# A change to a kernel

A Trainium2 kernel in raw Bass. Each change is traced through the code before it is run; then its result is given, and at the end why.

## The inputs

From the reference program:

~~~python
kernel_name = 'mk_decoder_preln_d1_seqx_r4_8a4c88'
~~~

The reference program's inputs, by name, type and shape:

~~~text
x: float32 [4, 1024, 256]
ctx_1024: float32 [4, 154, 256]
L0_attn_W_in: float32 [256, 1024]
L0_attn_conv_w: float32 [512, 4]
L0_attn_conv_b: float32 [512]
L0_attn_W_x: float32 [512, 32]
L0_attn_W_dt: float32 [512, 512]
L0_attn_b_dt: float32 [512]
L0_attn_A_log: float32 [512, 16]
L0_attn_D: float32 [512]
L0_attn_W_out: float32 [512, 256]
L0_xattn_hW: float32 [256, 256]
L0_xattn_hb: float32 [256]
L0_xattn_cW: float32 [256, 256]
L0_xattn_cb: float32 [256]
L0_xattn_qW: float32 [256, 256]
L0_xattn_qb: float32 [256]
L0_xattn_kW: float32 [256, 256]
L0_xattn_kb: float32 [256]
L0_xattn_vW: float32 [256, 256]
L0_xattn_vb: float32 [256]
L0_xattn_oW: float32 [256, 256]
L0_xattn_ob: float32 [256]
L0_ffn_norm_weight: float32 [256]
L0_ffn_gate_weight: bfloat16 [8, 256]
L0_ffn_gate_bias: bfloat16 [8]
L0_ffn_mlp1_weight: bfloat16 [8, 512, 256]
L0_ffn_mlp1_bias: bfloat16 [8, 512]
L0_ffn_mlp2_weight: bfloat16 [8, 256, 256]
L0_ffn_mlp2_bias: bfloat16 [8, 256]
~~~

## The kernel

This version passes the check below. Parts that the changes do not touch are left out, as marked.

~~~python
from contextlib import ExitStack
import concourse.bass as bass
from concourse import mybir
F32 = mybir.dt.float32
BF16 = mybir.dt.bfloat16
U32 = mybir.dt.uint32
ACT = mybir.ActivationFunctionType
ALU = mybir.AluOpType
AX_X = mybir.AxisListType.X
P = 128
HALF = 512
EPS = 1e-5
# ... lines 13 to 15 left out
def decoder_layer(nc, t, out):
    B, S, D = t["x"].shape
    DI = t["W_dt"].shape[0]
    N = t["A_log"].shape[1]
    KTAPS = t["conv_w"].shape[1]
# ... lines 21 to 23 left out
    LK = t["ctxT"].shape[1] // B
    DK, CT, TT = D // P, DI // P, S // P
    NH = S // HALF
    TH = TT // NH
    KEYS = LK // 2
    ALLK = B * LK
    assert NH == 2 and DK == 2 and I == 2 * P and LK % 2 == 0 and KEYS <= P and E * NH == N
    bd = nc.dram_tensor("b_rows", (B * N, S), F32, kind="Internal").ap()
    combd = nc.dram_tensor("combine_rows", (B * E, S), F32, kind="Internal").ap()
# ... lines 33 to 39 stand in the diff
    out_rows = out.rearrange("b s d -> (b s) d")
    with ExitStack() as ctx:
        def sb(name, shape, dt=F32):
            return ctx.enter_context(nc.sbuf_tensor(name, shape, dt))
        def sem(name):
            return ctx.enter_context(nc.semaphore(name))
        w_in = sb("w_in", [P, DK, 2 * DI])
        w_dt = sb("w_dt", [P, CT, DI])
        w_out = sb("w_out", [P, CT, D])
        w_x = sb("w_x", [P, CT, 2 * N])
        conv_w = sb("conv_w_sb", [P, CT, KTAPS])
        chan = sb("chan", [P, 3, CT])
# ... lines 52 to 72 left out
        xc = sb("xc", [P, CT, S])
# ... lines 74 to 81 left out
        work = sb("work", [P, 10240])
# ... lines 83 to 92 left out
        slots = [work[:, i * S:(i + 1) * S] for i in range(6)]
# ... lines 94 to 96 left out
        ex_sets = [[work[:, at + i * NH * HALF:at + (i + 1) * NH * HALF].rearrange("p (j t) -> p j t", j=2)
                    for i in range(4)] for at in (6144, 0)]
        gate_t = work[:, 6144:7168].rearrange("p (j t) -> p j t", j=2)
        gated_a = [work[:, at:at + NH * HALF].rearrange("p (j t) -> p j t", j=2) for at in (7168, 8192)]
        evicted = work[:, 9216:10240].rearrange("p (e t) -> p e t", e=2)
        b_bcs = [b_bc[:, :, :].rearrange("p c t -> p (c t)"), w_out[:, :, :].rearrange("p k n -> p (k n)")]
        xp = dtu[:, :, :].rearrange("p a s -> p (a s)")[:, 0:2 * (PAD + S)].rearrange("p (r s) -> p r s", r=2)
        soft = work[:, 0:CT * NH * HALF].rearrange("p (r t) -> p r t", r=CT * NH)
        QUARTERS = 4
# ... lines 106 to 117 stand in the diff
        assert TT * LK + LK <= 2048
        probsT = work[:, 2048:4096].rearrange("p (k t) -> p k t", k=2)
        square = work[:, 4096:5120].bitcast(BF16).rearrange("p (a d) -> p a d", a=TT)
        nf = work[:, 5120:6144].bitcast(BF16).rearrange("p (a d) -> p a d", a=TT)
        o = [6144]
        def small(*shape):
# ... lines 124 to 128 left out
            return work[:, o[0] - n:o[0]].rearrange(
# ... lines 130 to 182 left out
        w_early = sem("w_early")
# ... lines 184 to 188 left out
        act_scaled = sem("act_scaled")
        dve_scaled = sem("dve_scaled")
# ... lines 191 to 194 left out
        key_bias_loaded = sem("key_bias_loaded")
# ... lines 196 to 202 stand in the diff
        b_stored = sem("b_stored")
# ... lines 204 to 213 left out
        mm_ready = sem("mm_ready")
# ... lines 215 to 221 stand in the diff
        soft_ready = sem("soft_ready")
# ... lines 223 to 245 left out
        aw_ready = sem("aw_ready")
# ... lines 247 to 253 stand in the diff
        z_loaded = [sem("z_loaded0"), sem("z_loaded1")]
# ... lines 255 to 265 left out
        halves = range(NH)
        def x_jobs(tiles):
# ... lines 268 to 340 left out
        def wait_apart(eng, sem, value):
            eng.wait_ge(sem, value)
            eng.sem_inc(passed, 1)
# ... lines 344 to 389 left out
        def _(sp):
            def load_x(b, dst, loaded):
                for c in halves:
                    sp.dma_start(dst[:, c * TH:(c + 1) * TH, :],
                                 x_rows[bass.ds(b * S + c * HALF, HALF), :].rearrange("(a p) d -> p a d", p=P)
# ... lines 395 to 397 left out
            sp.dma_start(conv_w[:, :, :], t["conv_w"].rearrange("(k p) n -> p k n", p=P)).then_inc(w_first, 16)
# ... lines 399 to 405 stand in the diff
            sp.dma_start(w2_raw.rearrange("p (e k f) -> p e k f", e=E, k=2),
# ... lines 407 to 410 left out
            sp.dma_start(bias2_raw[32:32 + E, :], t["mlp2_b"]).then_inc(w_late, 16)
# ... lines 412 to 419 stand in the diff
                             bd[bass.ds(state(b, hf, it, par), 1), :].partition_broadcast(P)
                             ).then_inc(b_loaded[par], 16)
            def phases(ph):
                r, b = ph.c_row, ph.a_row
                if r is not None:
                    sp.dma_start(kq[:, :, :], kqd[bass.ds(r * P, P), :].rearrange("p (k f) -> p k f", k=DK)
# ... lines 426 to 433 stand in the diff
                    load_x(b, xn_a, x_in)
                if r is not None:
                    ph.wait_taken(sp, ("Y", CT - 1, NH - 1))
                    sp.dma_start(key_bias.rearrange("p (o f) -> p o f", o=1),
                                 k_rowd[bass.ds(r, 1), :].partition_broadcast(P)).then_inc(key_bias_loaded, 16)
                if r is not None:
                    ph.wait_taken(sp, ("V", TT - 1, 0))
                    sp.dma_start(x2d[bass.ds(r * S, S), :].rearrange("(a p) d -> p a d", p=P),
# ... lines 442 to 453 left out
                if r is not None:
                    ph.wait_taken(sp, ("CT", 0, NH - 1))
                    sp.dma_start(combd[bass.ds(r * E, E), :], rows[32:32 + E, :]).then_inc(comb_stored, 16)
                    wait_apart(sp, comb_stored, r * 16 + 16)
            def loop(b, bp):
                def load_res(hf):
                    wait_apart(sp, out_stored, (bp * 2 + hf) * 16 + STORE_CREDIT)
                    sp.dma_start(res[:, :, :],
                                 x2d[bass.ds(bp * S + hf * HALF, HALF), :].rearrange("(a p) d -> p a d", p=P)
                                 ).then_inc(res_loaded, 16)
                def store_out(hf):
                    wait_apart(sp, out_ready, bp * 2 + hf + 1)
                    sp.dma_start(out_rows[bass.ds(bp * S + hf * HALF, HALF), :].rearrange("(a p) d -> p a d", p=P),
# ... lines 467 to 469 left out
                def store_z(hf, it):
                    wait_apart(sp, z_kept, z_job(b, hf, it) + 1)
                    sp.dma_start(zd[:, :, bass.ds(it * P + hf * HALF, P)], z_kept_in[bp is not None]
# ... lines 473 to 479 stand in the diff
                        sp.dma_start(soft[:, c * CT:(c + 1) * CT, :], zd[:, :, c * HALF:(c + 1) * HALF]
# ... lines 481 to 530 left out
        def _(pool):
# ... lines 532 to 546 left out
            def norm_scale(n, row, c):
                tiles = slice(c * TH, (c + 1) * TH)
                pool.wait_ge(ve_ready[n], row * NH + c + 1)
                pool.tensor_tensor(rstd[:, tiles], ve[:, tiles], minus_half[:, tiles], ALU.pow
                                   ).then_inc(rstd_ready[n], 1)
            def phases(ph):
# ... lines 553 to 560 left out
                if b is not None:
                    ph.wait_mm(pool, ("T2" if r is not None else "T", DK - 1, NH - 1))
# ... lines 563 to 568 left out
                if b is not None:
                    pool.wait_ge(b_loaded[0], b * (2 * ITS) * 16 + 16)
                    for i, job in enumerate(steps):
                        _, d, c = job
                        cols = slice(c * HALF, (c + 1) * HALF)
                        if i < LAST_STEP:
                            ph.wait_taken(pool, job)
                            pool.tensor_tensor(dtu[:, d, cols], dt[:, d, cols], xc[:, d, cols],
                                               ALU.mult).then_inc(dtu_ready[0], 1)
# ... lines 578 to 582 left out
            def state_product(w, par, d):
                pool.wait_ge(hT_ready, (w - 1) * TT + HT_READY_CREDIT)
                pool.tensor_tensor(slot(par, d), dtu[:, d, :], b_bcs[par], ALU.mult).then_inc(dbu_ready, 1)
            def loop(b, bp):
                def weigh(hf, it, par):
# ... lines 588 to 590 left out
                    pool.tensor_tensor(ex_a, ex_a, wbc[:, 1 - par:2 - par, :].broadcast_to([P, 2, HALF]),
                                       ALU.mult).then_inc(aw_ready, 1)
                def add_evicted(hf, it, par):
                    for e in range(EVICTED):
                        pool.wait_ge(evict_ready, (state(b, hf, it, par) - 1) * EVICTED + e + 1)
                        pool.tensor_tensor(stage[:, e, :], stage[:, e, :], evicted[:, e, :],
                                           ALU.add).then_inc(evict_added, 1)
# ... lines 598 to 614 left out
                ph = phase_after(b)
# ... lines 616 to 621 stand in the diff
            over_rows(pool, phases, loop)
        @block.scalar
        def _(act):
# ... lines 625 to 627 left out
            for dst, name in ((qwT, "qWT"), (cwT, "cWT"), (kwT, "kWT"), (vwT, "vWT"), (owT, "oWT")):
                act.dma_start(dst, t[name].rearrange("(k p) f -> p k f", p=P)).then_inc(w_fold, 16)
# ... lines 630 to 635 left out
            for i, name in enumerate(("qb", "cb", "kb", "vb")):
                act.dma_start(fbias[:, i, :], t[name].rearrange("(k p) -> p k", p=P),
# ... lines 638 to 648 stand in the diff
                    what, k, c = fold_jobs[i]
                    bank = ps[:, FOLD_BANKS[i % 2], :]
                    keys = slice(c * KCH, (c + 1) * KCH)
                    act.wait_ge(fold_ready, i + 1)
                    if what == "WQH":
                        act.activation(wqh[:, k, :], bank[:, 0:D], ACT.Copy)
                        last = act.activation(bq[:, k, :], bank[:, D:D + 1], ACT.Identity, bias=fbias[:, 0, k:k + 1])
                    elif what in "ckv":
                        dst = cT[:, k, keys] if what == "c" else kT[k][:, keys]
                        last = act.activation(dst, bank[:, 0:KCH], ACT.Identity,
                                              bias=fbias[:, 1 + "ckv".index(what), k:k + 1])
                    elif what == "KQ":
                        for i in range(B // 2):
                            last = act.activation(kq_all[c * (B // 2) + i][:, k * LK:(k + 1) * LK],
                                                  bank[:, i * LK:(i + 1) * LK], ACT.Copy)
                    elif what == "KROW":
                        last = act.activation(k_row[:, keys], bank[0:1, 0:KCH], ACT.Copy)
                    elif what == "WQO":
                        last = act.activation(w_qo[:, k, :], bank[:, 0:D], ACT.Copy)
                    elif what == "OROW":
                        last = act.activation(o_row[0:1, :], bank[0:1, 0:D], ACT.Copy)
                    else:
                        last = act.activation(vo_all[k // 4][:, k % 4 * D:(k % 4 + 1) * D], bank[0:KEYS, 0:D], ACT.Copy)
                    last.then_inc(fold_kept, 1)
            def phases(ph):
                r, b = ph.c_row, ph.a_row
                def conv_in(d):
                    for c in halves:
# ... lines 677 to 695 stand in the diff
                def experts_in(c):
                    for _, k, _ in tiles_of("N", c):
                        ph.wait_mm(act, ("N", k, c))
                        act.activation(nfT[:, k, c * HALF:(c + 1) * HALF],
                                       ph.bank(("N", k, c)).bitcast(BF16)[:, 0:HALF], ACT.Copy
                                       ).then_inc(act_freed, 1)
                def keep_normed(kind, dst, c):
                    for job in tiles_of(kind, c):
                        ph.wait_mm(act, job)
                        act.activation(dst[:, job[1], c * HALF:(c + 1) * HALF], ph.bank(job), ACT.Copy
                                       ).then_inc(act_freed, 1)
                def score_exps(c):
                    act.wait_ge(negm_ready, r * NH + c + 1)
                    for job in tiles_of("Q", c):
                        a = job[1]
# ... lines 711 to 717 stand in the diff
                    conv_in(1)
                if r is not None:
                    for c in halves:
                        keep_normed("T2", xcT, c)
                        if b is None:
# ... lines 723 to 734 stand in the diff
                            act.activation(probsT[0:KEYS, job[1], c * HALF:(c + 1) * HALF],
# ... lines 736 to 742 stand in the diff
                    act.activation(bc_sb, ph.bank(("B", 0, 0))[:, 0:QUARTER], ACT.Copy).then_inc(act_freed, 1)
# ... lines 744 to 761 left out
                if r is not None:
                    act.wait_ge(gap_ready, r + 1)
                    act.activation(tw[:, 1, :], tw[:, 0, :], ACT.Exp).then_inc(gap_exp, 1)
                if b is not None:
                    soft_exps(4)
                if r is not None:
                    for c in halves:
                        ph.wait_mm(act, ("CT", 0, c))
                        act.activation(rows[32:32 + E, c * HALF:(c + 1) * HALF], ph.bank(("CT", 0, c))[0:E, :],
                                       ACT.Copy).then_inc(act_freed, 1)
                if b is not None:
# ... lines 773 to 776 left out
                    opening_decay(2)
# ... lines 778 to 783 stand in the diff
                    if r is not None:
# ... lines 785 to 787 left out
            def decay(b, alone, hf, it, par, d, opening=False, back=1):
                wait_apart(act, scan_done, state(b, hf, it, par) * CT + (d + 1 - (2 if alone or opening else back))
                           + SCAN_CREDIT)
                act.activation(decay_in(d, alone, opening), dt[:, d, :], ACT.Exp,
                               scale=a_neg[:, bass.ds(it * 2 + (d * N + hf * (N // 2) + par), 1)]
                               ).then_inc(exp_ready, 1)
# ... lines 794 to 800 stand in the diff
                    wait_apart(act, evict_added, w * EVICTED + EVICTED)
                    for e in range(EVICTED):
                        wait_apart(act, hT_ready, w * TT + (e + 1 + HT_READY_CREDIT))
                        act.activation(evicted[:, e, :], ps[:, e % HT_BANKS, :], ACT.Copy,
                                       scale=c_tok[:, e, bass.ds(n, 1)]).then_inc(evict_ready, 1)
                def gate_chain(hf, it, par, j):
                    s = state(bp, hf, it, par)
                    bank = ps[:, GATE_BANK, :]
                    def relu():
                        wait_apart(act, p1_ready, s * 4 + (j * 2 + 1))
                        act.activation(bank, bank, ACT.Relu, scale=-1.0,
                                       bias=bias1[:, bass.ds(it * 8 + (par * 4 + j), 1)]).then_inc(both_gate, 1)
                    def tanh_neg():
                        wait_apart(act, both_gate, s * 2 + (j + 1))
                        act.activation(gate_t[:, j, :], bank, ACT.Tanh, scale=-ALPHA / 2, bias=shift[:, 1:2]
# ... lines 816 to 819 left out
                def keep_z(hf, it):
                    n = z_job(b, hf, it)
                    wait_apart(act, z_stored, n * 16 + Z_CREDIT)
# ... lines 823 to 833 stand in the diff
                    col = 4 * E - 1 if turning else it * 8 + (par * 4 - 1)
                    wait_apart(act, p1_ready, state(bp, hf, it, par) * 4)
                    act.activation(bank, bank, ACT.Relu, scale=-1.0, bias=bias1[:, bass.ds(col, 1)]
                                   ).then_inc(both_linear, 1)
                def linear_in(hf, it, par, j):
                    bank = ps[:, LINEAR_BANK, :]
                    wait_apart(act, p1_ready, state(bp, hf, it, par) * 4 + (j * 2 + 2))
                    act.activation(bank, bank, ACT.Relu, scale=-1.0,
                                   bias=bias1[:, bass.ds(it * 8 + (par * 4 + 2 + j), 1)]).then_inc(both_linear, 1)
                def clip(n):
                    bank = ps[:, LINEAR_BANK, :]
                    wait_apart(act, both_linear, n)
                    act.activation(bank, bank, ACT.Relu, scale=-1.0, bias=shift[:, 2:3]).then_inc(both_clipped, 1)
# ... lines 847 to 892 left out
                def expert_only(hf, it, par):
# ... lines 894 to 897 left out
                    for j in range(2):
# ... lines 899 to 906 left out
                        act.activation(ex_l[:, j, :], ps[:, LINEAR_BANK, :], ACT.Relu, scale=-1.0,
                                       bias=bias1[:, bass.ds(col + (2 + j), 1)]).then_inc(l_ready, 1)
                    wait_apart(act, g_ready, n * 2 + 3)
                    act.activation(ex_t, ex_g, ACT.Tanh, scale=-ALPHA / 2, bias=shift[:, 1:2]
# ... lines 911 to 917 left out
                if bp is None:
# ... lines 919 to 930 stand in the diff
                                  res[:, :, :]).then_inc(out_stored, 16)
            over_rows(act, phases, loop)
        @block.vector
        def _(dve):
            links = {"a": 0, "c": 0}
            LINKS_A, LINKS_C = 4, 19
            def link(ph, kind, ins):
                row, per_row = (ph.a_row, LINKS_A) if kind == "a" else (ph.c_row, LINKS_C)
                n = links[kind] % per_row + 1
                links[kind] += 1
                ins.then_inc(chain[kind], 1)
                wait_apart(dve, chain[kind], row * per_row + n)
# ... lines 943 to 949 left out
            def norm_stats(ph, n, src, c):
                kind, row = ("a", ph.a_row) if n == 0 else ("c", ph.c_row)
                tiles = range(c * TH, (c + 1) * TH)
# ... lines 953 to 962 left out
            def norm_apply(ph, n, src, dst, done, c):
                dve.wait_ge(rstd_ready[n], (ph.a_row if n == 0 else ph.c_row) * NH + c + 1)
                for a in range(c * TH, (c + 1) * TH):
                    dve.tensor_scalar(dst[:, a, :], src[:, a, :], mv[:, a, 0:1], rstd[:, a:a + 1],
                                      ALU.subtract, ALU.mult).then_inc(done, 1)
            def phases(ph):
                r, b = ph.c_row, ph.a_row
                def convolve(d):
                    ph.wait_mm(dve, ("X", d, NH - 1))
                    ph.wait_taken(dve, ("X", d, NH - 1))
                    if d == 0:
                        dve.wait_ge(pad_ready, b + 1)
                    v, base = xc[:, d, :], b * CT * KTAPS + d * KTAPS
                    dve.tensor_scalar(v, xp[:, d % 2, 0:S], conv_w[:, d, 0:1], chan[:, 0, d:d + 1],
                                      ALU.mult, ALU.add).then_inc(conv_done, 1)
                    for k in range(1, KTAPS):
# ... lines 979 to 988 stand in the diff
                    dve.tensor_scalar(soft[:, i, :], ph.bank(steps[i]), chan[:, 1, d:d + 1], STEP_CAP,
                                      ALU.add, ALU.min).then_inc(cap_ready, 1)
                def step(i):
                    _, d, c = steps[i]
                    dve.wait_ge(soft_ready, b * CT * NH + i + 1)
                    dve.scalar_tensor_tensor(dt[:, d, c * HALF:(c + 1) * HALF], ph.bank(steps[i]),
                                             chan[:, 1, d:d + 1], soft[:, i, :],
                                             ALU.add, ALU.max).then_inc(dve_freed, 1)
                def add_to_stream(kind, c):
                    for job in tiles_of(kind, c):
                        a = job[1]
                        ph.wait_mm(dve, job)
                        dve.tensor_tensor(xt[:, a, :], xt[:, a, :], ph.bank(job)[:, 0:D], ALU.add
                                          ).then_inc(dve_freed, 1)
                    ph.wait_taken(dve, tiles_of(kind, c)[-1])
                def score_max(c):
                    tiles = slice(c * TH, (c + 1) * TH)
                    dve.wait_ge(key_bias_loaded, r * 16 + 16)
                    for job in tiles_of("Q", c):
# ... lines 1008 to 1010 left out
                        dve.tensor_tensor_reduce(probs[:, a, :], ph.bank(job)[:, 0:LK], key_bias, 1.0, -3.0e38,
                                                 ALU.add, ALU.max, mx[:, a:a + 1]).then_inc(dve_freed, 1)
# ... lines 1013 to 1015 left out
                def mean_square(c):
                    tiles = slice(c * TH, (c + 1) * TH)
# ... lines 1018 to 1020 left out
                def expert_input(c):
                    dve.wait_ge(rstd_ready[3], r * NH + c + 1)
                    for a in range(c * TH, (c + 1) * TH):
                        dve.scalar_tensor_tensor(nf[:, a, :], xc16[:, a, :], rstd[:, a:a + 1], norm_w[:, :],
                                                 ALU.mult, ALU.mult).then_inc(nf_ready, 1)
# ... lines 1026 to 1038 left out
                        score_max(0)
                    norm_apply(ph, 1, xt, xn_c, xn_c_ready, 1)
# ... lines 1041 to 1054 stand in the diff
                    for c in halves:
                        tiles = slice(c * TH, (c + 1) * TH)
                        dve.wait_ge(exp_probs, r * TT + (c + 1) * TH)
                        link(ph, "c", dve.reciprocal(rinv[:, tiles], rsum[:, tiles]))
                        for a in range(TT)[tiles]:
                            dve.tensor_scalar(probs[:, a, :], probs[:, a, :], rinv[:, a:a + 1], None, ALU.mult
                                              ).then_inc(probs_ready, 1)
# ... lines 1062 to 1069 stand in the diff
                    add_to_stream("V", 1)
                    norm_apply(ph, 2, xt, xc16, x16_ready, 0)
# ... lines 1072 to 1074 left out
                if b is not None:
                    if r is None:
                        dve.wait_ge(w_late, 7 * 16)
                        dve.tensor_scalar(w2[:, :], w2_raw, -0.5, None, ALU.mult).then_inc(dve_scaled, 1)
# ... lines 1079 to 1085 stand in the diff
                                                                               )[:, :, :, N:2 * N]
                                    ).then_inc(dve_freed, 1)
# ... lines 1088 to 1105 left out
                if b is not None:
# ... lines 1107 to 1117 left out
                    for i in (6, 7):
                        step(i)
# ... lines 1120 to 1125 stand in the diff
                        opening_scan(d)
                    wait_apart(dve, y_zeroed, b + 1)
            def scan(w, par, d, decays):
# ... lines 1129 to 1131 left out
                dve.tensor_tensor_scan(h, decays, h, 0.0, ALU.mult, ALU.add).then_inc(scan_done, 1)
            def route(ph):
                r = ph.c_row
                ph.wait_mm(dve, ("G", 0, 0))
                dve.tensor_tensor(lg16[:, :, :], ph.bank(("G", 0, 0))[:, 0:TT * E].rearrange("p (a e) -> p a e", e=E),
                                  gate_b[:, :, :].broadcast_to([P, TT, E]), ALU.add).then_inc(dve_freed, 1)
# ... lines 1138 to 1160 left out
                dve.tensor_tensor(comb[:, :, :], eq[:, 0, :, :], eq[:, 1, :, :], ALU.add).then_inc(comb_ready, 1)
            def loop(b, bp):
                def accumulate(hf, it, par, a):
# ... lines 1164 to 1166 left out
                    dve.scalar_tensor_tensor(stage[:, a, :], ps[:, a % HT_BANKS, :], c_tok[:, a, bass.ds(n, 1)],
                                             stage[:, a, :], ALU.mult, ALU.add).then_inc(hT_used, 1)
                def finalize(hf, part):
# ... lines 1170 to 1181 left out
                    elif part == 2:
                        dve.wait_ge(mix_taken, bp * 2 + hf + 2)
                        dve.scalar_tensor_tensor(mix[:, :], mix[:, :], 1.0, flat16, ALU.mult, ALU.add
                                                 ).then_inc(mix_added, 1)
                    elif part == 3:
                        dve.wait_ge(mix_added, bp * 2 + hf + 1)
                        dve.scalar_tensor_tensor(flat[:, first_half], mix[:, first_half], 1.0, flat[:, first_half],
                                                 ALU.mult, ALU.add)
# ... lines 1190 to 1201 stand in the diff
                        job = ("Y", d, c)
                        ph.wait_mm(dve, job)
                        dve.scalar_tensor_tensor(xc[:, d, cols], xc[:, d, cols], chan[:, 2, d:d + 1],
                                                 ph.bank(job), ALU.mult, ALU.add).then_inc(dve_freed, 1)
                def gated_product(ph, c):
# ... lines 1207 to 1212 stand in the diff
                    wait_apart(dve, both_neg, s * 2 + j + 1)
                    dve.scalar_tensor_tensor(gate_t[:, j, :], gate_t[:, j, :], 1.0, ps[:, GATE_BANK, :],
                                             ALU.add, ALU.mult).then_inc(both_u, 1)
                def linear_product(s, par, j):
# ... lines 1217 to 1220 left out
                    dve.scalar_tensor_tensor(gated_a[par][:, j, :], ps[:, LINEAR_BANK, :], 1.0 - LIMIT,
                                             gate_t[:, j, :], ALU.add, ALU.mult).then_inc(both_a, 1)
# ... lines 1223 to 1259 left out
                def expert_only(hf, it, par, first):
# ... lines 1261 to 1270 left out
                    dve.tensor_scalar(ex_l, ex_l, 2 * LIMIT, -1.0, ALU.min, ALU.mult).then_inc(lin_ready, 1)
                    wait_apart(dve, neg_ready, n + 1)
                    dve.scalar_tensor_tensor(ex_t, ex_t, 1.0, ex_g, ALU.add, ALU.mult).then_inc(u_ready, 1)
# ... lines 1274 to 1276 left out
                    dve.scalar_tensor_tensor(ex_a, ex_l, 1.0 + LIMIT, ex_t, ALU.add, ALU.mult
# ... lines 1278 to 1280 left out
                    dve.tensor_tensor(ex_a, ex_a, wbc[:, par:par + 1, :].broadcast_to([P, 2, HALF]),
                                      ALU.mult).then_inc(aw_ready, 1)
# ... lines 1283 to 1286 left out
                    turns(dve, expert_only)
# ... lines 1288 to 1299 stand in the diff
                    gated_product(ph, 0)
# ... lines 1301 to 1307 stand in the diff
                    for part in range(2 if b is not None else 0, 5):
# ... lines 1309 to 1312 left out
        def _(pe):
            pe.sem_inc(p2_ready, EX_CREDIT)
            pe.sem_inc(hT_ready, HT_READY_CREDIT)
            def fold(first, last_one):
# ... lines 1317 to 1319 left out
                for i in range(first, min(last_one, len(fold_jobs))):
                    what, k, c = fold_jobs[i]
                    bank = ps[:, FOLD_BANKS[i % 2], :]
                    cols = slice(k * P, (k + 1) * P)
# ... lines 1324 to 1340 left out
                    for n, (left, right) in enumerate(pairs):
                        dst = bank[0:left.shape[1], 0:right.shape[1]]
# ... lines 1343 to 1355 left out
            def phases(ph):
# ... lines 1357 to 1359 left out
                for job in ph.jobs:
                    if job[0] == "Y":
                        continue
                    {"O": job_o, "T": job_t, "X": job_x, "T2": job_t2, "Q": job_q,
                     "PT": job_pt, "V": job_v, "B": job_b, "C": job_c, "S": job_s, "N": job_n, "G": job_g,
# ... lines 1365 to 1374 left out
                transposes(ph, job, stage, ident)
# ... lines 1376 to 1383 stand in the diff
                for count in gated:
                    pe.wait_ge(count, r * CT + (a // TH + 1) * (CT // 2))
                product(ph.bank(job)[:, 0:D], [(xc[:, d, a * P:(a + 1) * P], w_out[:, d, :])
# ... lines 1387 to 1390 left out
            def job_x(ph, r, b, job):
# ... lines 1392 to 1396 left out
                product(ph.bank(job), [(w_in[:, k, d * P:(d + 1) * P], xnT[:, k, c * HALF:(c + 1) * HALF])
# ... lines 1398 to 1401 left out
            def job_q(ph, r, b, job):
# ... lines 1403 to 1406 left out
                dst = ph.bank(job)[:, 0:LK]
                product(dst, [(xcT[:, k, a * P:(a + 1) * P], kq[:, k, :]) for k in range(DK)]).then_inc(mm_ready, 1)
# ... lines 1409 to 1416 left out
            def job_v(ph, r, b, job):
# ... lines 1418 to 1420 left out
                tok = slice(a * P, (a + 1) * P)
                dst = ph.bank(job)[:, 0:D]
                for k in range(DK):
                    pe.matmul(dst, xcT[:, k, tok], w_qo[:, k, :], start=(k == 0), stop=False)
                for k in range(2):
                    mm = pe.matmul(dst, probsT[0:KEYS, k, tok], vo[:, k, :], start=False, stop=(k == 1))
                mm.then_inc(mm_ready, 1)
            def job_b(ph, r, b, job):
                if r is None:
                    pe.wait_ge(w_early, 4 * 16)
                ph.wait_bank(pe, job)
                pe.wait_ge(xc_ready, b * CT + CT)
                for d in range(CT):
                    for q in range(QUARTERS):
                        mm = pe.matmul(ph.bank(job)[q * 2 * N:(q + 1) * 2 * N, 0:QUARTER], w_x[:, d, :],
                                       xc[:, d, q * QUARTER:(q + 1) * QUARTER], start=(d == 0), stop=(d == CT - 1))
# ... lines 1437 to 1458 left out
            def job_g(ph, r, b, job):
                pe.wait_ge(w_late, 7 * 16)
                ph.wait_bank(pe, job)
                ph.wait_taken(pe, ("N", DK - 1, NH - 1))
# ... lines 1463 to 1475 left out
            def up_product(hf, it, par, j, g):
                wcol = (it * 2 + par) * (DK * 2 * I) + (j * P + g * I)
                for k in range(DK):
                    mm = pe.matmul(ps[:, GATE_BANK + g, :], w1[:, bass.ds(wcol + k * 2 * I, P)],
                                   nfT[:, k, hf * HALF:(hf + 1) * HALF], start=(k == 0), stop=(k == DK - 1))
                mm.then_inc(p1_ready, 1)
            def up_products(hf, it, par, j):
# ... lines 1483 to 1485 left out
                pe.wait_ge(l_ready, n + 1)
# ... lines 1487 to 1493 stand in the diff
                        if EVICTED <= a < 2 * EVICTED:
# ... lines 1495 to 1501 left out
                def bias_product(hf):
                    pe.wait_ge(mix_taken, bp * 2 + hf + 1)
                    if b is None and hf == 0:
                        phase_between(B).wait_taken(pe, ("CT", 0, NH - 1))
# ... lines 1506 to 1544 left out
                def body(hf, it, par, first):
# ... lines 1546 to 1548 left out
                    if hf == 0 and first:
                        if bp is not None:
# ... lines 1551 to 1553 left out
                            phase_between(b).wait_taken(pe, ("CT", 0, NH - 1))
# ... lines 1555 to 1628 left out
    E, I2, D = v[ffn + "mlp1_weight"].shape
# ... lines 1630 to 1652 left out
~~~

## The check

Each version is built for the chip and then run in the instruction-level simulator with its race detector on. The run must end, and the outputs must be finite and agree with the reference within bounds. A version can fail by a data race, a semaphore race, a deadlock, NaN or inf, wrong values, a read of memory that it has not written, or a refusal by the build. The simulator fills memory that was never written with NaN and refuses most reads of bytes that still belong to an earlier tile. The race detector takes semaphore waits and drains, with what follows from them, as order. Queue order serves between TensorE's matmuls and transposes, except in the row-tile case below; on another engine it does not order a compute instruction's write after an earlier compute instruction's read, whatever the distance. It also counts as data races, when nothing orders them, two engines on one PSUM bank and 32-partition quadrant, reads included; two matmuls from different row tiles of one tiling mode into one bank and quadrant; and two Pool instructions in which different Q7 cores both read or both write the same 16 partitions, the cores being counted from each operand's start partition. A wait on an engine's compute instruction covers its earlier compute instructions. Most reads of SBUF or PSUM bytes last written under another tensor's name are refused, padding included.

## Change 1, to the kernel above

~~~diff
--- before.py
+++ after.py
@@ -33,7 +33,6 @@
     kqd = nc.dram_tensor("kq_rows", (B * P, DK * LK), F32, kind="Internal").ap()
     vod = nc.dram_tensor("vo_rows", (B * KEYS, 2 * D), F32, kind="Internal").ap()
     k_rowd = nc.dram_tensor("key_bias_rows", (B, LK), F32, kind="Internal").ap()
-    w_outd = nc.dram_tensor("halved_w_out", (P, CT * D), F32, kind="Internal").ap()
     zd = nc.dram_tensor("z_rows", (P, CT * S), F32, kind="Internal").ap().rearrange("p (d t) -> p d t", d=CT)
     x2d = nc.dram_tensor("x2_rows", (B * S, D), F32, kind="Internal").ap()
     x_rows = t["x"].rearrange("b s d -> (b s) d")
@@ -106,12 +105,10 @@
         QUARTER = S // QUARTERS
         assert 2 * N * QUARTERS == P and QUARTER == 2 * P
         bc_sb = work[:, 6912:6912 + QUARTER]
-        TANH_AT = 8192
-        NORM_AT = TANH_AT - 8 * TT
+        NORM_AT = 8192 - 8 * TT
         stats = work[:, NORM_AT:NORM_AT + 6 * TT].rearrange("p (a n) -> p a n", n=6)
-        mv = work[:, NORM_AT + 6 * TT:TANH_AT].rearrange("p (a n) -> p a n", n=2)
+        mv = work[:, NORM_AT + 6 * TT:NORM_AT + 8 * TT].rearrange("p (a n) -> p a n", n=2)
         assert 6912 + S <= NORM_AT
-        tanh = work[:, TANH_AT:TANH_AT + 2 * S].rearrange("p (r t) -> p r t", r=2)
         xcT = dt[:, 0:DK, :]
         probs = work[:, 0:TT * LK].rearrange("p (a k) -> p a k", a=TT)
         key_bias = work[:, TT * LK:TT * LK + LK]
@@ -196,7 +193,6 @@
         pad_ready = sem("pad_ready")
         x_in = [sem("x_in0"), sem("x_in1")]
         xt_loaded = sem("xt_loaded")
-        w_out_saved = sem("w_out_saved")
         w_out_loaded = sem("w_out_loaded")
         y_zeroed = sem("y_zeroed")
         x2_stored = sem("x2_stored")
@@ -215,7 +211,6 @@
         act_freed = sem("act_freed")
         dve_freed = sem("dve_freed")
         conv_done = sem("conv_done")
-        tanh_done = sem("tanh_done")
         xc_ready = sem("xc_ready")
         cap_ready = sem("cap_ready")
         soft_exp = sem("soft_exp")
@@ -247,7 +242,7 @@
         p2_ready = sem("p2_ready")
         mix_taken = sem("mix_taken")
         out_ready = sem("out_ready")
-        gate_tanh = sem("gate_tanh")
+        gate_ready = sem("gate_ready")
         z_ready = sem("z_ready")
         z_kept = sem("z_kept")
         z_stored = sem("z_stored")
@@ -399,7 +394,7 @@
             for i, name in enumerate(("conv_b", "b_dt", "D_skip")):
                 sp.dma_start(chan[:, i, :], t[name].rearrange("(k p) -> p k", p=P),
                              allow_slow_non_contiguous=True).then_inc(w_first, 16)
-            for dst, name in ((w_x, "W_x"), (w_dt, "W_dt"), (w_out, "W_out")):
+            for dst, name in ((w_x, "W_x"), (w_dt, "W_dt")):
                 sp.dma_start(dst[:, :, :], t[name].rearrange("(k p) n -> p k n", p=P)).then_inc(w_early, 16)
             sp.dma_start(a_log.rearrange("p (k n) -> p k n", n=N),
                          t["A_log"].rearrange("(k p) n -> p k n", p=P)).then_inc(w_early, 16)
@@ -412,8 +407,6 @@
             sp.dma_start(gate_w[:, :, :], t["gate_wT"].rearrange("(k p) e -> p k e", p=P)).then_inc(w_late, 16)
             sp.dma_start(gate_b[:, :, :], t["gate_b"].partition_broadcast(P)).then_inc(w_late, 16)
             sp.dma_start(norm_w[:, :], t["norm_w"].partition_broadcast(P)).then_inc(w_late, 16)
-            sp.wait_ge(act_scaled, 3)
-            sp.dma_start(w_outd, w_out[:, :, :].rearrange("p k n -> p (k n)")).then_inc(w_out_saved, 16)
             def load_b(b, hf, it, par):
                 wait_apart(sp, dbu_ready, state(b, hf, it, par) * CT + CT)
                 sp.dma_start(b_bcs[par].rearrange("p (o t) -> p o t", o=1),
@@ -426,8 +419,6 @@
                                  ).then_inc(kv_loaded, 16)
                     sp.dma_start(vo[:, :, :], vod[bass.ds(r * KEYS, KEYS), :].rearrange("p (k f) -> p k f", k=2)
                                  ).then_inc(kv_loaded, 16)
-                else:
-                    sp.wait_ge(w_out_saved, 16)
                 if r is not None and b is not None:
                     ph.wait_mm(sp, ("Y", CT - 1, NH - 1))
                     sp.sem_inc(passed, 1)
@@ -473,7 +464,7 @@
                                  ).then_inc(z_stored, 16)
                 def load_head():
                     wait_apart(sp, dbu_ready, (b + 1) * (N * CT) + DBU_CREDIT)
-                    sp.dma_start(w_out[:, :, :].rearrange("p k n -> p (k n)"), w_outd).then_inc(w_out_loaded, 16)
+                    sp.dma_start(w_out[:, :, :], t["W_out"].rearrange("(k p) n -> p k n", p=P)).then_inc(w_out_loaded, 16)
                     wait_apart(sp, hT_ready, (b + 1) * (N * TT) - TT + HT_READY_CREDIT)
                     for c in halves:
                         wait_apart(sp, z_stored, z_job(b, c, ITS) * 16 + Z_CREDIT)
@@ -616,6 +607,7 @@
                 for c in halves:
                     for d in range(CT // 2):
                         ph.wait_taken(pool, ("Y", d, c))
+                        wait_apart(pool, gate_ready, b * CT * NH + c * CT + d + 1)
                         cols = slice(c * HALF, (c + 1) * HALF)
                         pool.tensor_tensor(xc[:, d, cols], xc[:, d, cols], dt[:, d, cols],
                                            ALU.mult).then_inc(gated[0], 1)
@@ -638,11 +630,10 @@
                               allow_slow_non_contiguous=True).then_inc(w_fold, 16)
             act.dma_start(ob_row, t["ob"].rearrange("(a f) -> a f", a=1)).then_inc(w_fold, 16)
             def scale_weights():
-                act.wait_ge(w_early, 4 * 16)
+                act.wait_ge(w_early, 3 * 16)
                 act.activation(a_neg[:, :], a_log, ACT.Exp).then_inc(act_scaled, 1)
                 act.wait_ge(act_scaled, 1)
                 act.activation(a_neg[:, :], a_neg[:, :], ACT.Copy, scale=-1.0).then_inc(act_scaled, 1)
-                act.activation(w_out[:, :, :], w_out[:, :, :], ACT.Copy, scale=0.5).then_inc(act_scaled, 1)
             def keep_folded(first, last_one):
                 act.wait_ge(w_fold, (FOLD_LOADS + 1) * 16)
                 for i in range(first, min(last_one, len(fold_jobs))):
@@ -677,19 +668,17 @@
                         ph.wait_mm(act, ("X", d, c))
                         act.activation(xp[:, d % 2, PAD + c * HALF:PAD + (c + 1) * HALF],
                                        ph.bank(("X", d, c)), ACT.Copy).then_inc(act_freed, 1)
-                def silu_tanh(d):
+                def silu(d):
                     act.wait_ge(conv_done, b * CT * KTAPS + (d + 1) * KTAPS)
-                    act.activation(tanh[:, d % 2, :], xc[:, d, :], ACT.Tanh).then_inc(tanh_done, 1)
+                    act.activation(xc[:, d, :], xc[:, d, :], ACT.Silu).then_inc(xc_ready, 1)
                 def soft_exps(*batch):
                     for i in batch:
                         act.wait_ge(cap_ready, b * CT * NH + i + 1)
                         act.activation(soft[:, i, :], soft[:, i, :], ACT.Exp).then_inc(soft_exp, 1)
                 def soft_logs(*batch):
-                    act.preload_act_table(ACT.Ln)
                     for i in batch:
                         act.wait_ge(soft_exp, b * CT * NH + i + 1)
                         act.activation(soft[:, i, :], soft[:, i, :], ACT.Ln, bias=1.0).then_inc(soft_ready, 1)
-                    act.preload_act_table(ACT.Exp)
                 def opening_decay(d):
                     ph.wait_taken(act, steps[d * NH + NH - 1])
                     decay(b, r is None, 0, 0, 0, d, opening=r is not None)
@@ -711,7 +700,9 @@
                         act.activation(probs[:, a, :], probs[:, a, :], ACT.Exp,
                                        scale=float(D) ** -0.5, bias=negm[:, a:a + 1], accum_out=rsum[:, a:a + 1]
                                        ).then_inc(exp_probs, 1)
-                if b is not None:
+                if b is None:
+                    act.preload_act_table(ACT.Exp)
+                else:
                     for c in halves:
                         keep_normed("T", xnT, c)
                     conv_in(0)
@@ -723,12 +714,15 @@
                             score_exps(c)
                 if b is not None:
                     for d in (0, 1):
-                        silu_tanh(d)
+                        silu(d)
                         conv_in(d + 2)
+                    if r is not None:
+                        act.preload_act_table(ACT.Exp)
                 if r is not None:
                     if b is not None:
                         for c in halves:
                             score_exps(c)
+                        act.preload_act_table(ACT.Silu)
                     for c in halves:
                         for job in tiles_of("PT", c):
                             ph.wait_mm(act, job)
@@ -736,7 +730,8 @@
                                            ph.bank(job)[0:KEYS, :], ACT.Copy).then_inc(act_freed, 1)
                 if b is not None:
                     for d in (2, 3):
-                        silu_tanh(d)
+                        silu(d)
+                    act.preload_act_table_set("natural_log_exp_and_others")
                     if r is None:
                         scale_weights()
                     ph.wait_mm(act, ("B", 0, 0))
@@ -778,6 +773,7 @@
                     soft_exps(7)
                     soft_logs(6, 7)
                     opening_decay(3)
+                    act.preload_act_table(ACT.Exp)
                 if b is None:
                     ph.wait_all_taken(act)
                 else:
@@ -794,7 +790,7 @@
             def loop(b, bp):
                 if bp is not None:
                     act.wait_ge(shift_set, 3)
-                    act.wait_ge(dve_scaled, 5)
+                    act.wait_ge(dve_scaled, 3)
                 def evict(hf, it, par):
                     w = state(b, hf, it, par) - 1
                     n = it * 2 + (hf * (N // 2) + par - 1)
@@ -823,11 +819,11 @@
                     wait_apart(act, z_ready, n + 1)
                     act.activation(z_kept_in[bp is not None], ps[:, 0, :].rearrange("p (d t) -> p d t", d=CT), ACT.Copy
                                    ).then_inc(z_kept, 1)
-                def gate_tanhs(c, tiles):
+                def gate_silus(c, tiles):
                     wait_apart(act, z_loaded[c], b * 16 + 16)
                     for d in tiles:
-                        act.activation(dt[:, d, c * HALF:(c + 1) * HALF], soft[:, c * CT + d, :], ACT.Tanh,
-                                       scale=0.5).then_inc(gate_tanh, 1)
+                        act.activation(dt[:, d, c * HALF:(c + 1) * HALF], soft[:, c * CT + d, :], ACT.Silu
+                                       ).then_inc(gate_ready, 1)
                 def late_linear(hf, it, par):
                     bank = ps[:, LINEAR_BANK, :]
                     turning = isinstance(it, int) and it * 2 + par == 0
@@ -919,12 +915,12 @@
                     turns_apart(body)
                 else:
                     turns(act, body)
-                gate_tanhs(0, range(2))
+                gate_silus(0, range(2))
                 evict(1, ITS, 0)
                 if bp is not None:
                     clip(state(bp, 1, ITS, 0) * 2)
-                gate_tanhs(0, range(2, CT))
-                gate_tanhs(1, range(CT))
+                gate_silus(0, range(2, CT))
+                gate_silus(1, range(CT))
                 if bp is not None:
                     wait_apart(act, out_ready, bp * 2 + 2)
                     act.dma_start(out_rows[bass.ds(bp * S + HALF, HALF), :].rearrange("(a p) d -> p a d", p=P),
@@ -979,10 +975,6 @@
                         dve.wait_ge(conv_done, base + k)
                         dve.scalar_tensor_tensor(v, xp[:, d % 2, k:k + S], conv_w[:, d, k:k + 1], v,
                                                  ALU.mult, ALU.add).then_inc(conv_done, 1)
-                def silu(d):
-                    dve.wait_ge(tanh_done, b * CT + d + 1)
-                    dve.scalar_tensor_tensor(xc[:, d, :], tanh[:, d % 2, :], 1.0, xc[:, d, :],
-                                             ALU.add, ALU.mult).then_inc(xc_ready, 1)
                 def cap(i):
                     ph.wait_mm(dve, steps[i])
                     d = steps[i][1]
@@ -1041,14 +1033,8 @@
                 if b is not None:
                     if r is None:
                         dve.wait_ge(w_first, 5 * 16)
-                        dve.tensor_scalar(conv_w[:, :, :], conv_w[:, :, :], 0.5, None, ALU.mult
-                                          ).then_inc(dve_scaled, 1)
-                        dve.tensor_scalar(chan[:, 0, :], chan[:, 0, :], 0.5, None, ALU.mult).then_inc(dve_scaled, 1)
-                        dve.wait_ge(dve_scaled, 2)
                     for d in (0, 1):
                         convolve(d)
-                    for d in (0, 1):
-                        silu(d)
                 if r is not None:
                     for c in halves if b is not None else (1,):
                         score_max(c)
@@ -1062,8 +1048,6 @@
                 if b is not None:
                     for d in (2, 3):
                         convolve(d)
-                    for d in (2, 3):
-                        silu(d)
                 if r is not None:
                     add_to_stream("V", 0)
                     norm_stats(ph, 2, xt, 0)
@@ -1079,7 +1063,7 @@
                         dve.tensor_copy(bias2[32:32 + E, :], bias2_raw[32:32 + E, :]).then_inc(dve_scaled, 1)
                         dve.tensor_scalar(bias1[:, :], bias1_raw[:, :], -1.0, LIMIT, ALU.mult, ALU.add
                                           ).then_inc(dve_scaled, 1)
-                        dve.wait_ge(dve_scaled, 5)
+                        dve.wait_ge(dve_scaled, 3)
                     ph.wait_mm(dve, ("C", 0, 0))
                     dve.tensor_copy(c_tok[:, :, :].rearrange("p (q u) n -> p q u n", u=2),
                                     ph.bank(("C", 0, 0))[:, 0:2 * P].rearrange("p (u q n) -> p q u n", u=2, q=QUARTERS
@@ -1120,6 +1104,7 @@
                     _, d, c = steps[LAST_STEP]
                     cols = slice(c * HALF, (c + 1) * HALF)
                     ph.wait_taken(dve, steps[LAST_STEP])
+                    dve.wait_ge(xc_ready, b * CT + CT)
                     dve.tensor_tensor(dtu[:, d, cols], dt[:, d, cols], xc[:, d, cols], ALU.mult
                                       ).then_inc(dtu_ready[1], 1)
                     for d in (2, 3):
@@ -1190,12 +1175,6 @@
                     else:
                         dve.scalar_tensor_tensor(flat[:, last_half], mix[:, last_half], 1.0, flat[:, last_half],
                                                  ALU.mult, ALU.add).then_inc(out_ready, 1)
-                def gate(c, tiles):
-                    cols = slice(c * HALF, (c + 1) * HALF)
-                    for d in tiles:
-                        wait_apart(dve, gate_tanh, b * CT * NH + c * CT + d + 1)
-                        dve.scalar_tensor_tensor(dt[:, d, cols], dt[:, d, cols], 1.0, soft[:, c * CT + d, :],
-                                                 ALU.add, ALU.mult)
                 def skip(ph, c):
                     cols = slice(c * HALF, (c + 1) * HALF)
                     for d in range(CT):
@@ -1207,6 +1186,7 @@
                     cols = slice(c * HALF, (c + 1) * HALF)
                     for d in range(CT // 2, CT):
                         ph.wait_taken(dve, ("Y", d, c))
+                        wait_apart(dve, gate_ready, b * CT * NH + c * CT + d + 1)
                         dve.tensor_tensor(xc[:, d, cols], xc[:, d, cols], dt[:, d, cols],
                                           ALU.mult).then_inc(gated[1], 1)
                 def gate_product(s, j):
@@ -1288,12 +1268,10 @@
                 else:
                     turns(dve, body)
                     ph = phase_after(b)
-                    gate(0, range(2))
                     if bp is not None:
                         linear_product(state(bp, 1, ITS, 0) - 1, 1, 1)
                     for a in range(EVICTED, 6):
                         accumulate(1, ITS, 0, a)
-                    gate(0, range(2, CT))
                     skip(ph, 0)
                     for a in range(6, TT):
                         accumulate(1, ITS, 0, a)
@@ -1301,7 +1279,6 @@
                     if bp is not None:
                         finalize(1, 0)
                         finalize(1, 1)
-                    gate(1, range(CT))
                     skip(ph, 1)
                     gated_product(ph, 1)
                 if bp is not None:
@@ -1376,8 +1353,6 @@
             def job_o(ph, r, b, job):
                 a = job[1]
                 ph.wait_bank(pe, job)
-                if a == 0:
-                    pe.wait_ge(act_scaled, 3)
                 if a == 2:
                     pe.wait_ge(mix_taken, r * 2 + 1)
                 pe.wait_ge(w_out_loaded, r * 16 + 16)
@@ -1487,7 +1462,7 @@
                 up_product(hf, it, par, j, 1)
             def loop(b, bp):
                 if bp is not None:
-                    pe.wait_ge(dve_scaled, 5)
+                    pe.wait_ge(dve_scaled, 3)
                 def transpose_states(w, par, tiles):
                     pe.wait_ge(scan_done, w * CT + CT + SCAN_CREDIT)
                     for a in tiles:
~~~

### Trace

1. The hunks, in the diff's order.
 - DRAM `w_outd` goes.
 - `tanh` at work[8192:8192+2S] goes; `mv` keeps its range, NORM_AT+6·TT to 8192.
 - Semaphores `w_out_saved` and `tanh_done` go; `gate_tanh` becomes `gate_ready`.
 - SP: W_out leaves the `w_early` loop; the save to `w_outd` and the wait on it go; `load_head` loads `w_out` from `t["W_out"]`.
 - Pool: `wait_apart(pool, gate_ready, ...)` before its gated products.
 - ACT: `scale_weights` waits `3 * 16` and drops the 0.5 scale of `w_out`; `silu_tanh` becomes an in-place `silu` on `xc`, incrementing `xc_ready`; table preloads move; `dve_scaled` wait 5 to 3; `gate_silus` writes `dt` from `soft`.
 - DVE: `silu`, `gate` and the two 0.5 scalings go; new waits on `xc_ready` and `gate_ready`; `dve_scaled` 5 to 3.
 - PE: `job_o` drops its `act_scaled` wait; `loop` waits `dve_scaled` 3.

2. Arithmetic. Formerly the conv weights and bias were halved, so xc held v/2, and (tanh(v/2)+1)·v/2 is silu(v). Now xc holds v and `ACT.Silu` yields silu(v). The gate was (tanh(z/2)+1)·z = 2·silu(z), balanced by w_out·0.5; now it is silu(z) with w_out unscaled. The scales agree. The Trainium skill's ScalarE page lists Silu among the activation functions.

3. `dve_scaled`. The two removed increments were conv_w and chan. Left are w2, bias2 and bias1: 3. The waits in DVE, ACT `loop` and PE `loop` all read 3. This closes.

4. `act_scaled`. Increments remaining: Exp and the Copy with scale -1.0, so 2. The printed waits on 3 were SP's save and `job_o`, and both are removed. The inner wait asks for 1. Closes for the printed lines.

5. `xc` in place. `silu(d)` waits conv_done at b·CT·KTAPS + (d+1)·KTAPS, which is the last tap of channel d, and DVE's taps wait on each other through `conv_done`. With d=0 the wait is KTAPS, with d=3 it is 4·KTAPS. DVE writes different xc[:, d] meanwhile. `conv_in(2)` overwrites xp row 0 after silu(0)'s wait has covered all reads of that row. Row 1 is the same with d=1. No race is found here.

6. `xc_ready` now comes from ACT, four per row. PE's `pe.wait_ge(xc_ready, b * CT + CT)` in `job_b` sees 4 for b=0 and 8 for b=1. DVE's product at LAST_STEP reads an xc that ACT now writes, and `dve.wait_ge(xc_ready, b * CT + CT)` covers it. Pool's reads follow `ph.wait_taken(pool, job)` on a step; DVE's or ACT's part in a step follows PE work behind `job_b`'s wait if B precedes S in the job list, whose order is not printed.

7. `gate_ready`. ACT's order is c=0 d=0,1, then 2,3, then c=1 d=0..3, reaching b·8+8. Pool's waits are b·8+1, +2, +5, +6; DVE's are +3, +4, +7, +8. Each names the increment of exactly its own slice, so dt is written before it is multiplied. Does ACT ever wait on those products before issuing the silus? Between them stand `evict(1, ITS, 0)` and `clip`, whose waits rest on evict_added, hT_ready and both_linear, not on `gated`. DVE no longer delays accumulate for the gate. This closes.

8. `w_out` memory. `b_bcs[1]` is the same storage. Before, SP saved it before loading B rows; now nothing reads it before `load_b` writes it. `load_head` still waits on dbu_ready of the whole row, which covers the last reader, and `job_o` still waits `w_out_loaded` at r·16+16. The rearranged DMA from `t["W_out"]` has the shape [P, CT, D] of the destination. Fine.

9. `w_early`. Which increments does it receive? The loop over `((w_x, "W_x"), (w_dt, "W_dt"))` gives 2·16 and the a_log DMA gives 16: total 48. It was 64 with W_out, which is what `act.wait_ge(w_early, 4 * 16)` asked, and the diff lowers that wait to `3 * 16`. Could a left-out line give another 16? Then the old total would be 80 and a wait for 64 would not establish that all the loads had landed, and the change to 3 would be short. The two old waits on 64 and the lowering to 48 agree with exactly four DMAs before and three now.

10. Who else waits on it? `job_b` in the kernel prints
 `if r is None: pe.wait_ge(w_early, 4 * 16)`.
 The hunks on PE stand at old 1376 to 1383 and at 1487 to 1493; `job_b` lies near 1426 to 1436, between them, so its line is unchanged. For the opening phase r is None and b = 0, and the job table has "B": job_b. PE then asks for 64 while the semaphore stops at 48. A semaphore has no other source here, and SP's loads on `w_early` are issued once, ahead of the rows.

11. What follows the stopped PE. ACT finishes silu(2), silu(3), `scale_weights` at 48, and then blocks on `ph.wait_mm(act, ("B", 0, 0))`. DVE blocks at `ph.wait_mm(dve, ("C", 0, 0))` or an earlier bank of PE. Pool waits for b_loaded or a taken step. SP waits for ACT to take the B job, on `act_freed`. None adds to `w_early`, so nothing can release PE. Operands and sizes do not alter this.

12. Remaining places. `preload_act_table_set("natural_log_exp_and_others")` names a set that the skill's ScalarE page describes as holding exp and ln; preloads decide no values as long as the builder places loads. Removing `tanh` frees space and adds no reader. Nothing there fails before PE's wait, on the printed lines.

13. Weighing. The one certain fault is PE's wait for 64 against 48, in the first row's B job, met on every schedule. A possible unordered Pool read of xc comes later and is only unproven. The forecast is a hang, with PE stopped at `w_early` and the other engines behind it.

Verdict before the run: it deadlocks (chance of passing: 3 in 100).

### Result

The version deadlocked.

~~~text
DeadlockException: Deadlock detected!
simulate(): machine quiescent with 17 timeline(s) still parked — deadlock:
  core 0 I-1694: parked on SemWait { wait: SyncWait { sync_type: semaphore, id: 141, ant_name: Some("mm_ready"), wait_mode: sem_ge_imm, wait_value: Some(13), wait_reg: None }, receive_overhead_ns: 8 }
  core 0 I-3976: parked on SemWait { wait: SyncWait { sync_type: semaphore, id: 141, ant_name: Some("mm_ready"), wait_mode: sem_ge_imm, wait_value: Some(14), wait_reg: None }, receive_overhead_ns: 7 }
[cut]
~~~

## Trying a fix

Step 10 found it. The two timelines shown before the cut are parked on `mm_ready` 13 and 14: four T and eight X jobs make 12, so likely ACT awaits B and DVE awaits C. PE's B job asks `w_early` for 64; three loads supply 48.

~~~diff
--- before.py
+++ after.py
@@ -1403,5 +1403,5 @@
             def job_b(ph, r, b, job):
                 if r is None:
-                    pe.wait_ge(w_early, 4 * 16)
+                    pe.wait_ge(w_early, 3 * 16)
                 ph.wait_bank(pe, job)
                 pe.wait_ge(xc_ready, b * CT + CT)
~~~

With 48 asked, the three remaining loads into `w_x`, `w_dt` and `a_log` satisfy PE's wait in full, so `w_x` has landed before B reads it and ACT and DVE can move on. No other printed wait asks for the old totals of `w_early`, `act_scaled` or `dve_scaled`. The remaining risk is a stale count in a left-out line, or an ordering fault around `xc`, `dt` or `soft` that the hang hid; the printed `gate_ready` waits make that unlikely. Chance of passing: 88 in 100.

The patched version passed the check.

The run confirms that 48 is reachable and enough for the check, and that nothing else in change 1 fails there; the patched version was not run on a chip. The patch cures the fault and gives up nothing of the change, since PE still waits for every remaining load. The cause's job counts and its ACT and DVE waits rest partly on the left-out job order. The printed lines show no other place to mend.

## Why change 1 failed

A wait for at least a count must not exceed the total of the increments that can reach the semaphore. This is arithmetic in the code, and the wait for all remaining loads still covers `w_x`. Before the change, the `w_out` load supplied 16 of the 64. On a chip the wait could not end either: the Trainium skill's page on debugging hangs lists unsatisfiable semaphore waits as a cause.

The trace in hindsight. The forecast of a deadlock was right. Steps 9 and 10 decided it, and both hold: the line in `job_b` lies outside every hunk, so the recount had to leave the diff.

Step 12's "Removing `tanh` frees space" holds only for columns inside `work`: `tanh` was a view into `work`, which keeps 10240 columns, so no SBUF is freed.

Step 6 left Pool's read of `xc` resting on an unprinted job order, and step 13 called it unproven. The patched version has the same accesses and passes with the race detector on, which settles it for the simulator only. Step 11's account of SP and Pool is not shown by the printed message.

To carry over. When a change removes an increment of a semaphore, whether a DMA or a compute instruction makes it, recount the increments and search every engine for waits on that semaphore, including those in functions the diff does not touch.
